# A change to a kernel

A Trainium2 kernel in raw Bass for eight cores. Each change is traced through the code before it is run; then its result is given, and at the end why.

## The reference

~~~python
import numpy as np
import jax
import jax.numpy as jnp
def _softmax(x, axis=-1):
    return jax.nn.softmax(x, axis=axis)
def _gelu(x):
    return jax.nn.gelu(x, approximate=True)
def _silu(x):
    return jax.nn.silu(x)
def _sigmoid(x):
    return jax.nn.sigmoid(x)
def _layernorm(x, axis=-1, eps=1e-5):
    m = jnp.mean(x, axis=axis, keepdims=True)
    v = jnp.var(x, axis=axis, keepdims=True)
    return (x - m) / jnp.sqrt(v + eps)
def _scatter_add(tgt, idx, src, axis=0):
    return tgt.at[idx].add(src)
def _segment_sum(src, seg, n):
    return jax.ops.segment_sum(src, seg, n)
kernel_name = 'mk_seq_preln_d1_jaxref_2048_3bf881'
def setup_inputs(seed: int = 0):
    np.random.seed(seed)
    _w = jnp.asarray
    def _L0_attn_setup():
        import jax, jax.numpy as jnp
        import numpy as np
        HIDDEN = 2048
        NUM_HEADS = 16
        HEAD_DIM = HIDDEN // NUM_HEADS
        RANK = 64
        BATCH = 1
        SEQ = 2048
        key = jax.random.key(seed)
        k1, k2, k3, k4, k5 = jax.random.split(key, 5)
        s_in = 0.02
        return {'hidden_states': jax.random.normal(k1, (BATCH, SEQ, HIDDEN), jnp.float32), 'Wq': jax.random.normal(k2, (RANK, HIDDEN), jnp.float32) * s_in, 'Wk': jax.random.normal(k3, (RANK, HIDDEN), jnp.float32) * s_in, 'Wv': jax.random.normal(k4, (HIDDEN, HIDDEN), jnp.float32) * s_in, 'Wo': jax.random.normal(k5, (HIDDEN, HIDDEN), jnp.float32) * s_in}
    _L0_attn_in = _L0_attn_setup()
    def _L0_ffn_setup():
        import jax, jax.numpy as jnp
        import numpy as np
        B, S, D, H = (4, 2048, 2048, 8192)
        def fwht(x):
            orig_shape = x.shape
            n = orig_shape[-1]
            x = x.reshape(-1, n)
            h = 1
            while h < n:
                xb = x.reshape(-1, n // (2 * h), 2, h)
                a = xb[:, :, 0, :]
                b = xb[:, :, 1, :]
                x = jnp.stack([a + b, a - b], axis=2).reshape(-1, n)
                h *= 2
            scale = jnp.asarray(1.0 / np.sqrt(n), dtype=x.dtype)
            return (x * scale).reshape(orig_shape)
        key = jax.random.key(seed)
        kx, k1, k2, k3 = jax.random.split(key, 4)
        x = jax.random.normal(kx, (B, S, D), dtype=jnp.float32)
        W1 = jax.random.normal(k1, (H, D), dtype=jnp.float32) * (1.0 / np.sqrt(D))
        W2 = jax.random.normal(k2, (D, H), dtype=jnp.float32) * (1.0 / np.sqrt(H))
        W3 = jax.random.normal(k3, (H, D), dtype=jnp.float32) * (1.0 / np.sqrt(D))
        return {'x': x, 'W1': W1, 'W2': W2, 'W3': W3}
    _L0_ffn_in = _L0_ffn_setup()
    _d = {
        "L0_attn_hidden_states": _L0_attn_in["hidden_states"],
        "L0_attn_Wq": _L0_attn_in["Wq"],
        "L0_attn_Wk": _L0_attn_in["Wk"],
        "L0_attn_Wv": _L0_attn_in["Wv"],
        "L0_attn_Wo": _L0_attn_in["Wo"],
        "L0_ffn_W1": _L0_ffn_in["W1"],
        "L0_ffn_W2": _L0_ffn_in["W2"],
        "L0_ffn_W3": _L0_ffn_in["W3"],
    }
    _x0 = _d["L0_attn_hidden_states"]
    _d["L0_attn_hidden_states"] = jax.random.normal(jax.random.fold_in(jax.random.key(seed), 1), (2, 4096, 2048), dtype=_x0.dtype)
    del _x0
    return _d
def reference(L0_attn_hidden_states, L0_attn_Wq, L0_attn_Wk, L0_attn_Wv, L0_attn_Wo, L0_ffn_W1, L0_ffn_W2, L0_ffn_W3):
    def _L0_attn_ref(hidden_states, Wq, Wk, Wv, Wo):
        import jax, jax.numpy as jnp
        import numpy as np
        HIDDEN = 2048
        NUM_HEADS = 16
        HEAD_DIM = HIDDEN // NUM_HEADS
        RANK = 64
        BATCH = 1
        SEQ = 2048
        b, s, _ = hidden_states.shape
        qf = hidden_states @ Wq.T
        kf = hidden_states @ Wk.T
        head_f = jnp.ones((NUM_HEADS, RANK), hidden_states.dtype)
        scores = jnp.einsum('hr,bir,bjr->bhij', head_f, qf, kf)
        attn = jax.nn.softmax(scores.astype(jnp.float32), axis=-1).astype(hidden_states.dtype)
        v = (hidden_states @ Wv.T).reshape(b, s, NUM_HEADS, HEAD_DIM).transpose(0, 2, 1, 3)
        out = jnp.einsum('bhij,bhjd->bhid', attn, v)
        out = out.transpose(0, 2, 1, 3).reshape(b, s, HIDDEN)
        return out @ Wo.T
    def _L0_ffn_ref(x, W1, W2, W3):
        import jax, jax.numpy as jnp
        import numpy as np
        B, S, D, H = (4, 2048, 2048, 8192)
        def fwht(x):
            orig_shape = x.shape
            n = orig_shape[-1]
            x = x.reshape(-1, n)
            h = 1
            while h < n:
                xb = x.reshape(-1, n // (2 * h), 2, h)
                a = xb[:, :, 0, :]
                b = xb[:, :, 1, :]
                x = jnp.stack([a + b, a - b], axis=2).reshape(-1, n)
                h *= 2
            scale = jnp.asarray(1.0 / np.sqrt(n), dtype=x.dtype)
            return (x * scale).reshape(orig_shape)
        up_gate = jnp.einsum('bsd,hd->bsh', x, W1)
        up_lin = jnp.einsum('bsd,hd->bsh', x, W3)
        hidden = jax.nn.silu(up_gate) * up_lin
        hidden = fwht(hidden)
        out = jnp.einsum('bsh,dh->bsd', hidden, W2)
        return out
    x = L0_attn_hidden_states
    x = x + _L0_attn_ref(_layernorm(x, axis=-1), L0_attn_Wq, L0_attn_Wk, L0_attn_Wv, L0_attn_Wo)
    x = x + _L0_ffn_ref(_layernorm(x, axis=-1), L0_ffn_W1, L0_ffn_W2, L0_ffn_W3)
    return x
~~~

## The kernel

This version passes the check below.

~~~python
import numpy as np
import ml_dtypes
import concourse.bass as bass
import concourse.mybir as mybir
from concourse.bass_utils import run_bass_kernel_spmd
from contextlib import ExitStack
F32 = mybir.dt.float32
BF16 = mybir.dt.bfloat16
U8 = mybir.dt.uint8
AF = mybir.ActivationFunctionType
ALU = mybir.AluOpType
AX = mybir.AxisListType.X
D = 2048
S = 4096
HD = 8192
NJ = S // 128
NG = NJ // 4
OWN = 1024
NI = OWN // 128
NA = HD // 128
EPS = 1e-5
FWHT_SCALE = 1.0 / float(np.sqrt(HD))
KB = 1024
UNITS = [(0, 0), (1, 0), (0, 1), (1, 1)] + [(a, tt) for a in range(2, NA) for tt in range(2)]
UNIT_OF = {at: u for u, at in enumerate(UNITS)}
def build_program():
    nc = bass.Bass("TRN2", target_bir_lowering=False)
    xT = nc.dram_tensor("xT", [NJ, 128, D], F32, kind="ExternalInput").ap()
    wqkH = nc.dram_tensor("wqkH", [128, 16 * 128], F32, kind="ExternalInput").ap()
    wvH = nc.dram_tensor("wvH", [16, 128, 16 * 128], F32, kind="ExternalInput").ap()
    woH = nc.dram_tensor("woH", [4, 128, 4 * D], F32, kind="ExternalInput").ap()
    w1H = nc.dram_tensor("w1H", [NA, 128, 16 * 128], F32, kind="ExternalInput").ap()
    w3H = nc.dram_tensor("w3H", [NA, 128, 16 * 128], F32, kind="ExternalInput").ap()
    w2H = nc.dram_tensor("w2H", [64, 128, 4 * 512], F32, kind="ExternalInput").ap()
    h128_in = nc.dram_tensor("h128", [128, 128], BF16, kind="ExternalInput").ap()
    h64p_in = nc.dram_tensor("h64p", [128, 128], BF16, kind="ExternalInput").ap()
    idt_in = nc.dram_tensor("idt", [128, 128], BF16, kind="ExternalInput").ap()
    out = nc.dram_tensor("out", [OWN, D], F32, kind="ExternalOutput").ap()
    x2_dram = nc.dram_tensor("x2_scratch", [OWN, D], F32, kind="Internal").ap()
    es = ExitStack()
    with es:
        def sb(name, shape, dtype):
            return es.enter_context(nc.sbuf_tensor(name, shape, dtype))
        def sem(name):
            return es.enter_context(nc.semaphore(name))
        def sems(name, n):
            return [sem(f"{name}{i}") for i in range(n)]
        idt = sb("idt_t", [128, 128], BF16)
        h128 = sb("h128_t", [128, 128], BF16)
        h64p = sb("h64p_t", [128, 128], BF16)
        onesf = sb("onesf", [128, 1], F32)
        eps_t = sb("eps_t", [128, 1], F32)
        bn = [sb(f"bn{i}", [128, 4, 6], F32) for i in range(2)]
        mv = sb("mv", [128, NJ, 2], F32)
        lnv = sb("lnv", [128, NJ], F32)
        rstd = sb("rstd", [128, NJ], F32)
        nmr = sb("nmr", [128, NJ], F32)
        mx = sb("mx", [128, 8, NG], F32)
        m_col = sb("m_col", [128, 8], F32)
        m_bf = sb("m_bf", [128, 8], BF16)
        linv = sb("linv", [128, 8], F32)
        pacc = sb("pacc", [128, 512], F32)
        ar = sb("arena", [128, 202 * KB], U8)
        R0, R1, R2, R3 = 0, 128 * KB, 160 * KB, 192 * KB
        def carve(off, dtype, *shape):
            nb = int(np.prod(shape)) * mybir.dt.size(dtype)
            ap = ar[:, off:off + nb].bitcast(dtype)
            if len(shape) == 2:
                ap = ap.rearrange("p (c t) -> p c t", c=shape[0], t=shape[1])
            if len(shape) == 3:
                ap = ap.rearrange("p (b c t) -> p b c t", b=shape[0], c=shape[1], t=shape[2])
            return ap
        y_tok = carve(R0, BF16, 4, NJ, 512)
        wo_sb = carve(R0, BF16, 16, D)
        u_sb = carve(R0 + 64 * KB, BF16, 16, OWN)
        y2n = [carve(R0 + (96 + 4 * i) * KB, BF16, 16, 128) for i in range(2)]
        xb = [carve(R0 + (104 + 8 * i) * KB, F32, 4, 512) for i in range(3)]
        hp = carve(R0, BF16, 64, OWN)
        pt = carve(R1, BF16, NJ, 512)
        wqk = carve(R1, BF16, 16, 128)
        y2 = carve(R1, BF16, 16, OWN)
        yT = [carve(R2 + 16 * KB * i, BF16, 16, 512) for i in range(2)]
        z_sb = carve(R2, BF16, 16, OWN)
        w1_sb = [carve(R2 + 8 * KB * i, BF16, 16, 128) for i in range(4)]
        w3_sb = [carve(R2 + 8 * KB * i + 4 * KB, BF16, 16, 128) for i in range(4)]
        w2_sb = [carve(R2 + 4 * KB * i if i < 8 else R1 + 4 * KB * (i - 8), BF16, 4, 512)
                 for i in range(16)]
        kf = carve(R3, BF16, S)
        qf = carve(R3 + 8 * KB, BF16, OWN)
        wv_sb = [carve(R3, BF16, 16, 128), carve(R3 + 4 * KB, BF16, 16, 128),
                 carve(R0 + 96 * KB, BF16, 16, 128), carve(R0 + 100 * KB, BF16, 16, 128)]
        sg = [carve(R3 + KB * i, BF16, 512) for i in range(4)]
        h1s = [carve(R3 + 4 * KB + 2 * KB * i, BF16, OWN) for i in range(2)]
        x3 = [carve(R3 + 2 * KB * i, F32, 512) for i in range(4)]
        pair = [es.enter_context(nc.psum_tensor(f"pp{i}", [128, 1024], F32)) for i in range(4)]
        bank = [pair[i // 2][:, (i % 2) * 512:(i % 2 + 1) * 512] for i in range(8)]
        bank_t = [b.bitcast(BF16).rearrange("p (c t) -> p c t", c=8, t=128) for b in bank]
        bank_bf = [b.bitcast(BF16) for b in bank]
        s_cst = sem("s_cst")
        s_idt = sem("s_idt")
        s_wqk = sem("s_wqk")
        s_x = sems("s_xld", NJ)
        s_bn = sem("s_bn")
        s_mv = sem("s_mv")
        s_rs = sem("s_rs")
        s_nmr = sem("s_nmr")
        s_nmD = sem("s_nmD")
        s_nmA = sem("s_nmA")
        s_T = sem("s_T")
        s_Te = sem("s_Te")
        s_K = sem("s_K")
        s_kf = sem("s_kf")
        s_S = sem("s_S")
        s_rm = sem("s_rm")
        s_mb = sem("s_mb")
        s_tr = sem("s_tr")
        s_aug = sem("s_aug")
        s_ST = sem("s_ST")
        s_exp = sem("s_exp")
        s_ay = sem("s_ay")
        s_z = sem("s_z")
        s_lred = sem("s_lred")
        s_l = sem("s_l")
        s_linv = sem("s_linv")
        s_wv = sems("s_wv", 4)
        s_v = sem("s_v")
        s_u = sem("s_u")
        s_wo = sems("s_wo", 4)
        s_wom = sem("s_wom")
        s_xb = sems("s_xb", 3)
        s_x2 = sem("s_x2")
        s_bn2 = sem("s_bn2")
        s_mv2 = sem("s_mv2")
        s_rs2 = sem("s_rs2")
        s_y2n = sem("s_y2n")
        s_xst = sems("s_xst", 3)
        s_T2 = sem("s_T2")
        s_y2e = sem("s_y2e")
        s_w1 = sems("s_w1_", 4)
        s_w3 = sems("s_w3_", 4)
        s_g = sem("s_g")
        s_lm = sem("s_lm")
        s_silu = sem("s_silu")
        s_hid = sem("s_hid")
        s_h = sem("s_h")
        s_h1e = sem("s_h1e")
        s_sc = sems("s_sc", 2)
        s_h64 = sem("s_h64")
        s_h2e = sem("s_h2e")
        s_w2 = sems("s_w2_", 16)
        s_w2m = sem("s_w2m")
        s_dn = sem("s_dn")
        s_x2l = sems("s_x2l", 4)
        s_x3 = sem("s_x3")
        s_out = sems("s_out", 4)
        N_CST = 3
        def kf_count(g):
            return g + 1 + min(g + 1, 2)
        def pool_program(e):
            def load_x(jc):
                e.dma_start(out=y_tok[:, :, jc, :],
                            in_=xT[jc, :, :].rearrange("p (b t) -> p b t", b=4, t=512)).then_inc(s_x[jc], 16)
            for jc in range(4):
                load_x(jc)
            e.dma_start(out=wqk.rearrange("p c q -> p (c q)"), in_=wqkH[:, :]).then_inc(s_wqk, 16)
            for jc in range(4, NJ):
                load_x(jc)
            def load_wv(i):
                e.dma_start(out=wv_sb[i % 4].rearrange("p c q -> p (c q)"),
                            in_=wvH[i, :, :]).then_inc(s_wv[i % 4], 16)
            def load_wo(q):
                e.dma_start(out=wo_sb[:, 4 * q:4 * q + 4, :].rearrange("p c o -> p (c o)"),
                            in_=woH[q, :, :]).then_inc(s_wo[q], 16)
            e.wait_ge(s_ST, 32)
            load_wv(0)
            load_wv(1)
            e.wait_ge(s_ay, 20)
            load_wo(0)
            load_wo(1)
            e.wait_ge(s_ay, 24)
            load_wo(2)
            load_wo(3)
            e.wait_ge(s_ay, 32)
            load_wv(2)
            load_wv(3)
            for i in range(4, 16):
                e.wait_ge(s_v, i - 3)
                load_wv(i)
            for a in range(NA):
                if a == 0:
                    e.wait_ge(s_v, 16)
                if a >= 4:
                    e.wait_ge(s_g, UNIT_OF[a - 4, 1] + 1)
                e.dma_start(out=w1_sb[a % 4].rearrange("p c q -> p (c q)"),
                            in_=w1H[a, :, :]).then_inc(s_w1[a % 4], 16)
                if a >= 4:
                    e.wait_ge(s_lm, UNIT_OF[a - 4, 1] + 1)
                e.dma_start(out=w3_sb[a % 4].rearrange("p c q -> p (c q)"),
                            in_=w3H[a, :, :]).then_inc(s_w3[a % 4], 16)
            for q in range(64):
                if q < 8:
                    if q % 2 == 0:
                        e.wait_ge(s_g, UNIT_OF[60 + q // 2, 1] + 1)
                    else:
                        e.wait_ge(s_lm, UNIT_OF[60 + q // 2, 1] + 1)
                elif q < 16:
                    e.wait_ge(s_lm, 128)
                else:
                    ob, bq = divmod(q, 16)
                    e.wait_ge(s_w2m, (2 * ob - 1) * 16 + bq + 1)
                e.dma_start(out=w2_sb[q % 16].rearrange("p c o -> p (c o)"),
                            in_=w2H[q, :, :]).then_inc(s_w2[q % 16], 16)
        def sp_program(e):
            e.dma_start(out=idt[:, :], in_=idt_in[:, :]).then_inc(s_idt, 16)
            e.dma_start(out=h128[:, :], in_=h128_in[:, :]).then_inc(s_idt, 16)
            e.dma_start(out=h64p[:, :], in_=h64p_in[:, :]).then_inc(s_idt, 16)
            def load_xb(ic):
                e.dma_start(out=xb[ic % 3].rearrange("p b t -> p (b t)"),
                            in_=xT[ic, :, :]).then_inc(s_xb[ic % 3], 16)
            e.wait_ge(s_ay, 32)
            for ic in range(3):
                load_xb(ic)
            for ic in range(NI):
                e.wait_ge(s_x2, 4 * ic + 4)
                e.dma_start(out=x2_dram[ic * 128:(ic + 1) * 128, :],
                            in_=xb[ic % 3].rearrange("p b t -> p (b t)")).then_inc(s_xst[ic % 3], 16)
                if ic + 3 < NI:
                    e.wait_ge(s_xst[ic % 3], 16 * (ic // 3 + 1))
                    e.wait_ge(s_y2n, ic + 1)
                    load_xb(ic + 3)
            e.wait_ge(s_xst[0], 48)
            e.wait_ge(s_xst[1], 48)
            e.wait_ge(s_xst[2], 32)
            e.wait_ge(s_wom, 32)
            e.wait_ge(s_y2n, NI)
            e.wait_ge(s_T2, 2 * NI)
            for a in range(NA):
                e.wait_ge(s_h1e, UNIT_OF[a, 1] + 1)
                for s in range(2):
                    e.dma_start(out=hp[s * 64 + a:s * 64 + a + 1, :, :],
                                in_=h1s[a % 2][s * 64:(s + 1) * 64, :]).then_inc(s_sc[a % 2], 16)
            e.wait_ge(s_sc[0], 32 * 32)
            e.wait_ge(s_sc[1], 32 * 32)
            e.wait_ge(s_h, 128)
            for n in range(32):
                p, tc = divmod(n, 4)
                ob, tg = divmod(p, 2)
                tch = tg * 4 + tc
                if n >= 4:
                    e.wait_ge(s_out[n % 4], 16 * (n // 4))
                e.dma_start(out=x3[n % 4],
                            in_=x2_dram[tch * 128:(tch + 1) * 128,
                                        ob * 512:(ob + 1) * 512]).then_inc(s_x2l[n % 4], 16)
            for k in range(4):
                e.wait_ge(s_out[k], 16 * 8)
        def act_program(e):
            def rs(jc):
                e.wait_ge(s_mv, jc + 1)
                e.activation(lnv[:, jc:jc + 1], mv[:, jc, 1:2], AF.Ln, bias=eps_t[:, :]).then_inc(s_rs, 1)
                e.wait_ge(s_rs, 2 * jc + 1)
                e.activation(rstd[:, jc:jc + 1], lnv[:, jc:jc + 1], AF.Exp, scale=-0.5).then_inc(s_rs, 1)
            def norm_act(jc):
                e.wait_ge(s_nmr, jc // 2 + 1)
                yv = y_tok[:, :, jc, :]
                e.activation(yv, yv, AF.Identity, bias=nmr[:, jc:jc + 1],
                             scale=rstd[:, jc:jc + 1]).then_inc(s_nmA, 1)
            def t_evict(jc):
                g, j4 = divmod(jc, 4)
                if g >= 2 and j4 == 0:
                    e.wait_ge(s_K, g - 1)
                for h in range(2):
                    n = 2 * jc + h
                    e.wait_ge(s_T, n + 1)
                    e.copy(yT[g % 2][:, 8 * h:8 * h + 8, j4 * 128:(j4 + 1) * 128],
                           bank_t[n % 4]).then_inc(s_Te, 1)
            def kf_evict(g):
                e.wait_ge(s_K, g + 1)
                if g < 2:
                    e.copy(qf[0:64, g * 512:(g + 1) * 512], bank[4][0:64, :]).then_inc(s_kf, 1)
                e.copy(kf[0:64, g * 512:(g + 1) * 512], bank[4][64:128, :]).then_inc(s_kf, 1)
            e.wait_ge(s_cst, N_CST)
            for jc in range(NJ):
                rs(jc)
                if jc >= 1 and (jc - 1) % 2 == 1:
                    norm_act(jc - 1)
                if jc >= 2:
                    t_evict(jc - 2)
                if jc % 4 == 2 and jc >= 4:
                    kf_evict(jc // 4 - 1)
            norm_act(NJ - 1)
            t_evict(NJ - 2)
            t_evict(NJ - 1)
            kf_evict(NG - 1)
            for hf in range(2):
                if hf == 1:
                    e.wait_ge(s_ay, 16)
                    e.wait_ge(s_lred, 8)
                for jp in range(16):
                    e.wait_ge(s_ST, 16 * hf + jp + 1)
                    e.activation(pt[:, 2 * jp:2 * jp + 2, :], pair[jp % 2][:, :],
                                 AF.Exp).then_inc(s_exp, 1)
                for dc in range(16):
                    e.wait_ge(s_ay, 16 * hf + dc + 1)
                    b = 4 + dc if dc < 4 else dc % 4
                    e.copy(z_sb[:, dc, hf * 512:(hf + 1) * 512], bank[b]).then_inc(s_z, 1)
            for i in range(16):
                e.wait_ge(s_v, i + 1)
                e.copy(u_sb[:, i, :], pair[i % 4][:, :]).then_inc(s_u, 1)
            def rs2(ic):
                e.wait_ge(s_mv2, ic + 1)
                e.activation(lnv[:, ic:ic + 1], mv[:, ic, 1:2], AF.Ln, bias=eps_t[:, :]).then_inc(s_rs2, 1)
                e.wait_ge(s_rs2, 2 * ic + 1)
                e.activation(rstd[:, ic:ic + 1], lnv[:, ic:ic + 1], AF.Exp, scale=-0.5).then_inc(s_rs2, 1)
            def y2_evict(ic):
                for h in range(2):
                    e.wait_ge(s_T2, 2 * ic + h + 1)
                    e.copy(y2[:, 8 * h:8 * h + 8, ic * 128:(ic + 1) * 128],
                           bank_t[6 + h]).then_inc(s_y2e, 1)
            rs2(0)
            for ic in range(1, NI):
                y2_evict(ic - 1)
                rs2(ic)
            def silu(u):
                e.wait_ge(s_g, u + 1)
                if u >= 4:
                    e.wait_ge(s_h, u - 3)
                e.activation(sg[u % 4], bank[u % 2], AF.Silu).then_inc(s_silu, 1)
            def h1_evict(u):
                a, tt = UNITS[u]
                e.wait_ge(s_h, u + 1)
                if a >= 2 and tt == 0:
                    e.wait_ge(s_sc[a % 2], 32 * (a // 2))
                e.copy(h1s[a % 2][:, tt * 512:(tt + 1) * 512], bank[4 + u % 2]).then_inc(s_h1e, 1)
            silu(0)
            y2_evict(NI - 1)
            for u in range(1, 128):
                silu(u)
                h1_evict(u - 1)
            h1_evict(127)
            for b in range(64):
                e.wait_ge(s_h64, b + 1)
                e.activation(hp[:, b, :], pair[2 + b % 2][:, :], AF.Copy,
                             scale=FWHT_SCALE).then_inc(s_h2e, 1)
            for n in range(32):
                p, tc = divmod(n, 4)
                ob, tg = divmod(p, 2)
                tch = tg * 4 + tc
                e.wait_ge(s_x3, n + 1)
                e.dma_start(out=out[tch * 128:(tch + 1) * 128, ob * 512:(ob + 1) * 512],
                            in_=x3[n % 4]).then_inc(s_out[n % 4], 16)
        def dve_program(e):
            e.memset(onesf[:, :], 1.0).then_inc(s_cst, 1)
            e.memset(eps_t[:, :], EPS).then_inc(s_cst, 1)
            e.memset(kf[64:65, :], 1.0).then_inc(s_cst, 1)
            def stats(jc):
                e.wait_ge(s_x[jc], 16)
                for b in range(4):
                    e.bn_stats(bn[jc % 2][:, b, :], y_tok[:, b, jc, :]).then_inc(s_bn, 1)
                e.wait_ge(s_bn, 4 * jc + 4)
                e.bn_aggr(mv[:, jc, :], bn[jc % 2][:, :, :]).then_inc(s_mv, 1)
            def norm(jc):
                e.wait_ge(s_rs, 2 * jc + 2)
                if jc % 2 == 0:
                    yv = y_tok[:, :, jc, :]
                    e.tensor_scalar(yv, yv, mv[:, jc, 0:1], rstd[:, jc:jc + 1],
                                    ALU.subtract, ALU.mult).then_inc(s_nmD, 1)
                else:
                    e.scalar_tensor_tensor(nmr[:, jc:jc + 1], mv[:, jc, 0:1], -1.0,
                                           rstd[:, jc:jc + 1], ALU.mult, ALU.mult).then_inc(s_nmr, 1)
            def row_max(n, ic, g, b):
                e.wait_ge(s_S, n + 1)
                e.reduce_max(mx[:, ic, g:g + 1], bank[b], axis=AX).then_inc(s_rm, 1)
            def max_row(hf, b):
                e.wait_ge(s_rm, 32 * hf + 32)
                e.reduce_max(m_col[:, 4 * hf:4 * hf + 4], mx[:, 4 * hf:4 * hf + 4, :],
                             axis=AX).then_inc(s_mb, 1)
                e.wait_ge(s_mb, 2 * hf + 1)
                e.tensor_copy(m_bf[:, 4 * hf:4 * hf + 4], m_col[:, 4 * hf:4 * hf + 4]).then_inc(s_mb, 1)
                e.wait_ge(s_tr, hf + 1)
                e.tensor_scalar_mul(qf[64:65, hf * 512:(hf + 1) * 512], bank_bf[b][0:1, 0:512],
                                    -1.0).then_inc(s_aug, 1)
            def l_reduce(hf, k):
                e.wait_ge(s_exp, 16 * hf + 16)
                if hf == 1:
                    e.wait_ge(s_l, 1)
                e.reduce_sum(pacc[:, 64 * k:64 * k + 64],
                             pt[:, :, 64 * k:64 * k + 64].rearrange("p j i -> p i j"),
                             axis=AX).then_inc(s_lred, 1)
            def l_inverse(hf):
                e.wait_ge(s_l, hf + 1)
                e.reciprocal(linv[:, 4 * hf:4 * hf + 4], bank[4][:, 0:4]).then_inc(s_linv, 1)
            for jc in range(NJ):
                stats(jc)
                if jc >= 1:
                    norm(jc - 1)
                if jc % 4 == 3 and jc >= 4:
                    for ic in range(4):
                        n = 4 * (jc // 4 - 1) + ic
                        row_max(n, ic, jc // 4 - 1, 5 + n % 3)
            norm(NJ - 1)
            for ic in range(4):
                n = 4 * (NG - 1) + ic
                row_max(n, ic, NG - 1, 5 + n % 3)
            max_row(0, 4)
            for k in range(8):
                for m in range(4 * k, 4 * k + 4):
                    row_max(32 + m, 4 + m // 8, m % 8, 4 + m % 4)
                l_reduce(0, k)
            max_row(1, 5)
            l_inverse(0)
            for k in range(8):
                l_reduce(1, k)
            l_inverse(1)
            def norm2(ic):
                e.wait_ge(s_rs2, 2 * ic + 2)
                if ic >= 2:
                    e.wait_ge(s_T2, 2 * (ic - 2) + 2)
                e.tensor_scalar(y2n[ic % 2].rearrange("p c t -> p (c t)"),
                                xb[ic % 3].rearrange("p b t -> p (b t)"),
                                mv[:, ic, 0:1], rstd[:, ic:ic + 1],
                                ALU.subtract, ALU.mult).then_inc(s_y2n, 1)
            e.wait_ge(s_v, 16)
            for ic in range(NI):
                e.wait_ge(s_xb[ic % 3], 16 * (ic // 3 + 1))
                for ob in range(4):
                    n = 4 * ic + ob
                    xv = xb[ic % 3][:, ob, :]
                    e.wait_ge(s_wom, n + 1)
                    if n == 0:
                        e.wait_ge(s_linv, 2)
                    e.scalar_tensor_tensor(xv, bank[n % 6], linv[:, ic:ic + 1], xv,
                                           ALU.mult, ALU.add).then_inc(s_x2, 1)
                    if ob == 0 and ic >= 1:
                        norm2(ic - 1)
                    e.wait_ge(s_x2, n + 1)
                    e.bn_stats(bn[ic % 2][:, ob, :], xv).then_inc(s_bn2, 1)
                e.wait_ge(s_bn2, 4 * ic + 4)
                e.bn_aggr(mv[:, ic, :], bn[ic % 2][:, :, :]).then_inc(s_mv2, 1)
            norm2(NI - 1)
            for u in range(128):
                e.wait_ge(s_silu, u + 1)
                e.wait_ge(s_lm, u + 1)
                e.tensor_tensor(sg[u % 4], sg[u % 4], bank[2 + u % 2], ALU.mult).then_inc(s_hid, 1)
            for n in range(32):
                p, tc = divmod(n, 4)
                e.wait_ge(s_dn, n + 1)
                e.wait_ge(s_x2l[n % 4], 16 * (n // 4 + 1))
                e.tensor_tensor(x3[n % 4], x3[n % 4], bank[4 * (p % 2) + tc], ALU.add).then_inc(s_x3, 1)
        def pe_program(e):
            def y_cols(jc, dc):
                return y_tok[:, dc // 4, jc, (dc % 4) * 128:(dc % 4 + 1) * 128]
            def transposes(jc):
                if jc % 2 == 0:
                    e.wait_ge(s_nmD, jc // 2 + 1)
                else:
                    e.wait_ge(s_nmA, jc // 2 + 1)
                for h in range(2):
                    n = 2 * jc + h
                    if n >= 4:
                        e.wait_ge(s_Te, n - 3)
                    for c in range(8):
                        mm = e.transpose(bank_t[n % 4][:, c, :], y_cols(jc, 8 * h + c), idt[:, :])
                    mm.then_inc(s_T, 1)
            def kq(g):
                if g == 0:
                    e.wait_ge(s_wqk, 16)
                else:
                    e.wait_ge(s_kf, kf_count(g - 1))
                e.wait_ge(s_Te, 8 * g + 8)
                for c in range(16):
                    mm = e.matmul(bank[4], wqk[:, c, :], yT[g % 2][:, c, :],
                                  start=(c == 0), stop=(c == 15))
                mm.then_inc(s_K, 1)
            def score(n, ii, j, b):
                e.matmul(bank[b], qf[0:64, ii * 128:(ii + 1) * 128], kf[0:64, j * 512:(j + 1) * 512],
                         start=True, stop=True).then_inc(s_S, 1)
            def scores0(g):
                e.wait_ge(s_kf, kf_count(g))
                for ic in range(4):
                    n = 4 * g + ic
                    if n >= 3:
                        e.wait_ge(s_rm, n - 2)
                    score(n, ic, g, 5 + n % 3)
            def max_transpose(hf, b):
                e.wait_ge(s_mb, 2 * hf + 2)
                for ic in range(4):
                    mm = e.transpose(bank_bf[b][0:1, ic * 128:(ic + 1) * 128],
                                     m_bf[:, 4 * hf + ic:4 * hf + ic + 1], idt[:, :])
                mm.then_inc(s_tr, 1)
            def scores_t(hf, jp):
                if jp >= 2:
                    e.wait_ge(s_exp, 16 * hf + jp - 1)
                for h in range(2):
                    jc = 2 * jp + h
                    mm = e.matmul(bank[2 * (jp % 2) + h], kf[0:65, jc * 128:(jc + 1) * 128],
                                  qf[0:65, hf * 512:(hf + 1) * 512], start=True, stop=True)
                mm.then_inc(s_ST, 1)
            def l_matmul(hf):
                e.wait_ge(s_lred, 8 * hf + 8)
                for ic in range(4):
                    mm = e.matmul(bank[4][:, ic:ic + 1], pacc[:, ic * 128:(ic + 1) * 128], onesf[:, :],
                                  start=True, stop=True)
                mm.then_inc(s_l, 1)
            e.wait_ge(s_idt, 48)
            for jc in range(NJ):
                transposes(jc)
                if jc % 4 == 1 and jc >= 4:
                    kq(jc // 4 - 1)
                if jc % 4 == 2 and jc >= 4:
                    scores0(jc // 4 - 1)
            kq(NG - 1)
            scores0(NG - 1)
            e.wait_ge(s_kf, kf_count(NG - 1))
            max_transpose(0, 4)
            for hf in range(2):
                e.wait_ge(s_aug, hf + 1)
                e.wait_ge(s_rm, 32 * hf + 32)
                if hf == 0:
                    e.wait_ge(s_Te, 64)
                else:
                    e.wait_ge(s_z, 14)
                scores_t(hf, 0)
                if hf == 1:
                    e.wait_ge(s_z, 16)
                    e.wait_ge(s_linv, 1)
                scores_t(hf, 1)
                for jp in range(16):
                    e.wait_ge(s_exp, 16 * hf + jp + 1)
                    for jc in (2 * jp, 2 * jp + 1):
                        for dc in range(4):
                            mm = e.matmul(bank[4 + dc], y_cols(jc, dc), pt[:, jc, :],
                                          start=(jc == 0), stop=(jc == NJ - 1))
                            if jc == NJ - 1:
                                mm.then_inc(s_ay, 1)
                    if jp + 2 < 16:
                        scores_t(hf, jp + 2)
                for dc in range(4, 16):
                    if dc >= 8:
                        e.wait_ge(s_z, 16 * hf + dc - 3)
                    for jc in range(NJ):
                        mm = e.matmul(bank[dc % 4], y_cols(jc, dc), pt[:, jc, :],
                                      start=(jc == 0), stop=(jc == NJ - 1))
                    mm.then_inc(s_ay, 1)
                    if hf == 0 and dc < 12:
                        for m in range(4 * (dc - 4), 4 * (dc - 4) + 4):
                            if m < 4:
                                e.wait_ge(s_z, m + 1)
                            else:
                                e.wait_ge(s_rm, 32 + m - 3)
                            score(32 + m, 4 + m // 8, m % 8, 4 + m % 4)
                    if hf == 0 and dc == 13:
                        e.wait_ge(s_rm, 64)
                        max_transpose(1, 5)
                    if dc == 13:
                        e.wait_ge(s_z, 16 * hf + 4)
                        l_matmul(hf)
            for i in range(16):
                e.wait_ge(s_wv[i % 4], 16 * (i // 4 + 1))
                if i == 2:
                    e.wait_ge(s_linv, 2)
                if i >= 4:
                    e.wait_ge(s_u, i - 3)
                for c in range(16):
                    if i == 0:
                        e.wait_ge(s_z, 16 + max(c + 1, 14))
                    if i == 1 and c == 0:
                        e.wait_ge(s_z, 32)
                    for hf in range(2):
                        mm = e.matmul(bank[2 * (i % 4) + hf], wv_sb[i % 4][:, c, :],
                                      z_sb[:, c, hf * 512:(hf + 1) * 512],
                                      start=(c == 0), stop=(c == 15))
                mm.then_inc(s_v, 1)
            def t2(ic):
                e.wait_ge(s_y2n, ic + 1)
                for h in range(2):
                    if ic >= 1:
                        e.wait_ge(s_y2e, 2 * (ic - 1) + h + 1)
                    for c in range(8):
                        mm = e.transpose(bank_t[6 + h][:, c, :], y2n[ic % 2][:, 8 * h + c, :], idt[:, :])
                    mm.then_inc(s_T2, 1)
            for ic in range(NI):
                for ob in range(4):
                    n = 4 * ic + ob
                    if n >= 6:
                        e.wait_ge(s_x2, n - 5)
                    for c in range(16):
                        if n == 0:
                            if c % 4 == 0:
                                e.wait_ge(s_wo[c // 4], 16)
                            e.wait_ge(s_u, max(c + 1, 13))
                        mm = e.matmul(bank[n % 6], u_sb[:, c, ic * 128:(ic + 1) * 128],
                                      wo_sb[:, c, ob * 512:(ob + 1) * 512],
                                      start=(c == 0), stop=(c == 15))
                    mm.then_inc(s_wom, 1)
                    if ob == 2 and ic >= 1:
                        t2(ic - 1)
            def had128(u):
                e.wait_ge(s_hid, u + 1)
                if u >= 2:
                    e.wait_ge(s_h1e, u - 1)
                e.matmul(bank[4 + u % 2], h128[:, :], sg[u % 4], start=True, stop=True).then_inc(s_h, 1)
            for u in range(128):
                a, tt = UNITS[u]
                e.wait_ge(s_w1[a % 4], 16 * (a // 4 + 1))
                e.wait_ge(s_y2e, 8 * tt + 8)
                if u < 2:
                    e.wait_ge(s_x2, 31 + u)
                else:
                    e.wait_ge(s_silu, u - 1)
                for c in range(16):
                    mm = e.matmul(bank[u % 2], w1_sb[a % 4][:, c, :], y2[:, c, tt * 512:(tt + 1) * 512],
                                  start=(c == 0), stop=(c == 15))
                mm.then_inc(s_g, 1)
                if u >= 1:
                    had128(u - 1)
                e.wait_ge(s_w3[a % 4], 16 * (a // 4 + 1))
                if u >= 2:
                    e.wait_ge(s_hid, u - 1)
                for c in range(16):
                    mm = e.matmul(bank[2 + u % 2], w3_sb[a % 4][:, c, :], y2[:, c, tt * 512:(tt + 1) * 512],
                                  start=(c == 0), stop=(c == 15))
                mm.then_inc(s_lm, 1)
                if u == 0:
                    t2(NI - 1)
            had128(127)
            def had64(b):
                if b >= 2:
                    e.wait_ge(s_h2e, b - 1)
                for h in range(2):
                    mm = e.matmul(bank[4 + 2 * (b % 2) + h], h64p[:, :], hp[:, b, h * 512:(h + 1) * 512],
                                  start=True, stop=True)
                mm.then_inc(s_h64, 1)
            e.wait_ge(s_sc[0], 32 * 32)
            e.wait_ge(s_sc[1], 32 * 32)
            e.wait_ge(s_silu, 128)
            e.wait_ge(s_hid, 128)
            e.wait_ge(s_h1e, 128)
            had64(0)
            had64(1)
            for p in range(8):
                ob, tg = divmod(p, 2)
                for b in range(64):
                    q = 16 * ob + b // 4
                    if b % 4 == 0:
                        e.wait_ge(s_w2[q % 16], 16 * (ob + 1))
                    if p == 0:
                        e.wait_ge(s_h2e, b + 1)
                    if p == 1 and b == 0:
                        e.wait_ge(s_h2e, 64)
                    for tc in range(4):
                        if p >= 2 and b == 0:
                            e.wait_ge(s_x3, 4 * (p - 2) + tc + 1)
                        mm = e.matmul(bank[4 * (p % 2) + tc],
                                      hp[:, b, (4 * tg + tc) * 128:(4 * tg + tc + 1) * 128],
                                      w2_sb[q % 16][:, b % 4, :], start=(b == 0), stop=(b == 63))
                        if b == 63:
                            mm.then_inc(s_dn, 1)
                    if b % 4 == 3 and b != 63:
                        mm.then_inc(s_w2m, 1)
                    if p == 0 and b + 2 < 64:
                        had64(b + 2)
        with nc.Block() as block:
            block.gpsimd(pool_program)
            block.sync(sp_program)
            block.scalar(act_program)
            block.vector(dve_program)
            block.tensor(pe_program)
    return nc
def _hadamard(n):
    h = np.array([[1.0]], dtype=np.float32)
    while h.shape[0] < n:
        h = np.block([[h, h], [h, -h]])
    return h
def prep_inputs(L0_attn_hidden_states, L0_attn_Wq, L0_attn_Wk, L0_attn_Wv,
                L0_attn_Wo, L0_ffn_W1, L0_ffn_W2, L0_ffn_W3):
    x = np.asarray(L0_attn_hidden_states)
    wqkT = np.concatenate([np.asarray(L0_attn_Wq), np.asarray(L0_attn_Wk)], axis=0).T
    wvT = np.asarray(L0_attn_Wv).T
    woT = np.asarray(L0_attn_Wo).T
    w1T = np.asarray(L0_ffn_W1).T
    w3T = np.asarray(L0_ffn_W3).T
    w2T = np.asarray(L0_ffn_W2).T
    base = {
        "wqkH": np.ascontiguousarray(
            wqkT.reshape(16, 128, 128).transpose(1, 0, 2).reshape(128, 16 * 128)),
        "wvH": np.ascontiguousarray(
            wvT.reshape(16, 128, 16, 128).transpose(2, 1, 0, 3).reshape(16, 128, 16 * 128)),
        "woH": np.ascontiguousarray(
            woT.reshape(4, 4, 128, D).transpose(0, 2, 1, 3).reshape(4, 128, 4 * D)),
        "w1H": np.ascontiguousarray(
            w1T.reshape(16, 128, NA, 128).transpose(2, 1, 0, 3).reshape(NA, 128, 16 * 128)),
        "w3H": np.ascontiguousarray(
            w3T.reshape(16, 128, NA, 128).transpose(2, 1, 0, 3).reshape(NA, 128, 16 * 128)),
        "w2H": np.ascontiguousarray(
            w2T.reshape(64, 2, 16, 4, 4, 512).transpose(4, 2, 1, 0, 3, 5).reshape(64, 128, 4 * 512)),
        "idt": np.eye(128, dtype=ml_dtypes.bfloat16),
        "h128": _hadamard(128).astype(ml_dtypes.bfloat16),
    }
    h64 = _hadamard(64)
    h64p = np.zeros((128, 128), dtype=np.float32)
    h64p[0:64, 0:64] = h64
    h64p[64:128, 64:128] = h64
    base["h64p"] = h64p.astype(ml_dtypes.bfloat16)
    in_maps = []
    for core in range(8):
        b, r = core // 4, core % 4
        m = dict(base)
        m["xT"] = np.ascontiguousarray(np.roll(x[b], -r * OWN, axis=0).reshape(NJ, 128, D))
        in_maps.append(m)
    return in_maps
def kernel(**inputs):
    in_maps = prep_inputs(**inputs)
    nc = build_program()
    res = run_bass_kernel_spmd(nc, in_maps, core_ids=list(range(8)))
    out = np.empty((2, S, D), dtype=np.float32)
    for core in range(8):
        b, r = core // 4, core % 4
        out[b, r * OWN:(r + 1) * OWN, :] = res.results[core]["out"]
    return out
~~~

## The check

Each version is built for the chip and then run in the instruction-level simulator with its race detector on. The run must end, and the outputs must be finite and agree with the reference within bounds. A version can fail by a data race, a semaphore race, a deadlock, NaN or inf, wrong values, a read of memory that it has not written, or a refusal by the build. The simulator fills memory that was never written with NaN and refuses most reads of bytes that still belong to an earlier tile.

## Change 1, to the kernel above

~~~diff
--- before.py
+++ after.py
@@ -147,6 +147,7 @@
         s_sc = sems("s_sc", 2)
         s_h64 = sem("s_h64")
         s_h2e = sem("s_h2e")
+        s_h2d = sem("s_h2d")
         s_w2 = sems("s_w2_", 16)
         s_w2m = sem("s_w2m")
         s_dn = sem("s_dn")
@@ -337,9 +338,10 @@
                 silu(u)
                 h1_evict(u - 1)
             h1_evict(127)
-            for b in range(64):
-                e.wait_ge(s_h64, b + 1)
-                e.activation(hp[:, b, :], pair[2 + b % 2][:, :], AF.Copy,
+            for t in range(64):
+                k, h = divmod(t, 2)
+                e.wait_ge(s_h64, 4 * t + 4)
+                e.activation(hp[:, 2 * k, h * 512:(h + 1) * 512], bank[4 + 2 * (t % 2)], AF.Copy,
                              scale=FWHT_SCALE).then_inc(s_h2e, 1)
             for n in range(32):
                 p, tc = divmod(n, 4)
@@ -441,6 +443,11 @@
                 e.wait_ge(s_silu, u + 1)
                 e.wait_ge(s_lm, u + 1)
                 e.tensor_tensor(sg[u % 4], sg[u % 4], bank[2 + u % 2], ALU.mult).then_inc(s_hid, 1)
+            for t in range(64):
+                k, h = divmod(t, 2)
+                e.wait_ge(s_h64, 4 * t + 4)
+                e.tensor_scalar_mul(hp[:, 2 * k + 1, h * 512:(h + 1) * 512],
+                                    bank[5 + 2 * (t % 2)], FWHT_SCALE).then_inc(s_h2d, 1)
             for n in range(32):
                 p, tc = divmod(n, 4)
                 e.wait_ge(s_dn, n + 1)
@@ -623,13 +630,23 @@
                 if u == 0:
                     t2(NI - 1)
             had128(127)
-            def had64(b):
-                if b >= 2:
-                    e.wait_ge(s_h2e, b - 1)
-                for h in range(2):
-                    mm = e.matmul(bank[4 + 2 * (b % 2) + h], h64p[:, :], hp[:, b, h * 512:(h + 1) * 512],
-                                  start=True, stop=True)
-                mm.then_inc(s_h64, 1)
+            def had64(t):
+                k, h = divmod(t, 2)
+                if t >= 2:
+                    e.wait_ge(s_h2e, t - 1)
+                    e.wait_ge(s_h2d, t - 1)
+                bank_a = bank[4 + 2 * (t % 2)]
+                bank_b = bank[5 + 2 * (t % 2)]
+                cols = slice(h * 512, (h + 1) * 512)
+                lo, hi = slice(0, 64), slice(64, 128)
+                e.matmul(bank_a[lo, :], h64p[lo, 0:64], hp[lo, 2 * k, cols],
+                         start=True, stop=True).then_inc(s_h64, 1)
+                e.matmul(bank_b[lo, :], h64p[hi, 64:128], hp[hi, 2 * k + 1, cols],
+                         start=True, stop=True).then_inc(s_h64, 1)
+                e.matmul(bank_a[hi, :], h64p[lo, 0:64], hp[lo, 2 * k + 1, cols],
+                         start=True, stop=True).then_inc(s_h64, 1)
+                e.matmul(bank_b[hi, :], h64p[hi, 64:128], hp[hi, 2 * k, cols],
+                         start=True, stop=True).then_inc(s_h64, 1)
             e.wait_ge(s_sc[0], 32 * 32)
             e.wait_ge(s_sc[1], 32 * 32)
             e.wait_ge(s_silu, 128)
@@ -643,10 +660,13 @@
                     q = 16 * ob + b // 4
                     if b % 4 == 0:
                         e.wait_ge(s_w2[q % 16], 16 * (ob + 1))
-                    if p == 0:
+                    if p == 0 and b % 2 == 0:
                         e.wait_ge(s_h2e, b + 1)
+                    if p == 0 and b % 2 == 1:
+                        e.wait_ge(s_h2d, b)
                     if p == 1 and b == 0:
                         e.wait_ge(s_h2e, 64)
+                        e.wait_ge(s_h2d, 64)
                     for tc in range(4):
                         if p >= 2 and b == 0:
                             e.wait_ge(s_x3, 4 * (p - 2) + tc + 1)
@@ -671,6 +691,15 @@
     while h.shape[0] < n:
         h = np.block([[h, h], [h, -h]])
     return h
+def _down_rows():
+    rows = np.empty((64, 128), dtype=np.int64)
+    a = np.arange(64) * 128
+    for k in range(32):
+        rows[2 * k, 0:64] = a + 2 * k
+        rows[2 * k, 64:128] = a + 2 * k + 1
+        rows[2 * k + 1, 0:64] = a + 64 + 2 * k + 1
+        rows[2 * k + 1, 64:128] = a + 64 + 2 * k
+    return rows
 def prep_inputs(L0_attn_hidden_states, L0_attn_Wq, L0_attn_Wk, L0_attn_Wv,
                 L0_attn_Wo, L0_ffn_W1, L0_ffn_W2, L0_ffn_W3):
     x = np.asarray(L0_attn_hidden_states)
@@ -692,7 +721,7 @@
         "w3H": np.ascontiguousarray(
             w3T.reshape(16, 128, NA, 128).transpose(2, 1, 0, 3).reshape(NA, 128, 16 * 128)),
         "w2H": np.ascontiguousarray(
-            w2T.reshape(64, 2, 16, 4, 4, 512).transpose(4, 2, 1, 0, 3, 5).reshape(64, 128, 4 * 512)),
+            w2T[_down_rows()].reshape(16, 4, 128, 4, 512).transpose(3, 0, 2, 1, 4).reshape(64, 128, 4 * 512)),
         "idt": np.eye(128, dtype=ml_dtypes.bfloat16),
         "h128": _hadamard(128).astype(ml_dtypes.bfloat16),
     }
~~~

### Trace

1. The hunks in order.
 - One new semaphore, `s_h2d`.
 - ACT's final-Hadamard eviction: 64 trips on `[128, 512]` pieces. It reads `bank[4 + 2*(t%2)]`, writes `hp[:, 2k, half h]`, increments `s_h2e`.
 - DVE gains 64 trips before the output adds. They read `bank[5 + 2*(t%2)]`, write `hp[:, 2k+1, half h]`, increment `s_h2d`.
 - PE `had64(t)`: four 64x64 matmuls over banks 4..7, each incrementing `s_h64`, with waits on `s_h2e` and `s_h2d`.
 - PE down projection: even `b` waits `s_h2e`, odd `b` waits `s_h2d`, and `p == 1` waits for 64 of both.
 - Host: `_down_rows` and a new `w2H` reordering.

2. Semaphore count. The list grows by one name. The large groups are 32 (`s_xld`), 16 (`s_w2_`) and a number of fours; the total is well below the 256 that the Trainium skill's overview gives. No SBUF or PSUM is added.

3. Operands of the matmuls. `h64p[lo, 0:64]` and `hp[lo, 2*k, cols]` start at partition 0. `h64p[hi, 64:128]` and `hp[hi, ...]` start at partition 64. Contraction is 64 in all four, and the moving size is 512 fp32 columns, one bank. Outputs start at partition 0 or 64. The Trainium skill's TensorE page takes the tile row from the inputs' start partition and the column from the output's, at 0/32/64/96, so the tiles are (0,0), (64,0), (0,64), (64,64). All four are legal. Slicing an already sliced bank is the form `bank[4][0:64, :]` already has.

4. Do two row tiles meet in one bank? The PSUM page warns that different row tiles may not write one bank together. `bank_a[lo, :]` and `bank_a[hi, :]` both come from inputs at `lo`; `bank_b[lo, :]` and `bank_b[hi, :]` both come from inputs at `hi`. So bank_a sees only row tile 0 and bank_b only row tile 64; within a bank the two are different column tiles on disjoint partitions. For t=0 the banks are 4 and 5, for t=1 they are 6 and 7, for t=2 again 4 and 5. `start=True` clears only the quadrants each output covers: 0-1 or 2-3. That closes.

5. Who used banks 4..7 before? Banks 4 and 5 held `had128` results; PE waits `s_h1e` 128 before `had64(0)`. Banks 6 and 7 held `t2` transposes; PE waited `s_y2e` 16 in the first `tt = 1` unit. The down matmuls at p=0 use banks 0..3, freed by `e.wait_ge(s_silu, 128)` and `e.wait_ge(s_hid, 128)`. Nothing old remains.

6. Bank reuse. `had64(2)` waits `s_h2e >= 1` and `s_h2d >= 1`: both evictions of t=0. `had64(32)` waits 31 of each, so trips 0..30, and t=30 was the last to use banks 4 and 5. `had64(63)` waits 62, covering t=61. ACT reads only even banks and DVE only odd ones, so the two engines never share a bank.

7. Is the in-place write safe? `had64(t)` reads all of `hp[:, 2k:2k+2, half h]` across its four matmuls; ACT overwrites block 2k and DVE block 2k+1. In particular the fourth matmul reads `hp[hi, 2k]`, which ACT overwrites. Both engines wait `s_h64 >= 4t+4`: 4 at t=0, 128 at t=31, 256 at t=63. Could increments of `had64(t+1)` fill the count early? All increments are from PE matmuls, and the TensorE page says matmuls start and complete in program order, row tiles included; so 4t+4 is met exactly by trip t's fourth. Trip t+1 reads the other half of the columns or the next pair of blocks, so it does not overlap trip t's writes.

8. Who wrote `hp` first? SP's scatter, and PE waits `s_sc[0]` and `s_sc[1]` for the full 1024 before `had64(0)`. ACT and DVE inherit that through `s_h64`. Every (pair, half) is read once and written back once: k runs 0..31, h 0..1.

9. The down waits look short. For even b, `s_h2e >= b+1` covers trips 0..b, and t=b is k=b/2 with h=0 only. Is half 1 missing? At p=0, `ob, tg = 0, 0`, so the read columns are `tc*128` with tc 0..3, columns 0..511: only half 0. For b=0 it is 1, for b=62 it is 63 (t=62). For odd b, `s_h2d >= b`: b=1 needs trip 0, b=33 needs trip 32, b=63 needs trip 62. Each is exactly the trip that wrote half 0 of that block. At p=1 the read is columns 512..1023, and the waits for 64 on both semaphores cover them all; they also free banks 4..7 for p=1.

10. Deadlock. Trips 0 and 1 are issued ahead, then `had64(b + 2)` at the end of down block b. Block 62 needs trip 62, issued after block 60. Block 63 needs trip 62 also. Trip 63 is issued after block 61 and needs trip 61's evictions, which need only `s_h64` 248, already issued. ACT reaches its loop after `h1_evict(127)`, DVE after the last `s_hid`. DVE's output adds now come after its 64 trips, but PE does not wait on `s_x3` until p=2, and p=0 and p=1 do not need them. `s_w2m` and `s_dn` still hang on the down matmul's `mm`; `had64` has no outer `mm` to disturb.

11. New neighbours on DVE. The last `tensor_tensor` writes `sg`; the first new `tensor_scalar_mul` reads bank 5 and writes `hp`, so no same-engine dependence exists. It has one PSUM input, an immediate and a bf16 SBUF output, which is legal. After the 64th trip the x3 adds touch other memory.

12. Values. After the evictions, block 2k holds at lo the result of s=0, b'=2k, and at hi s=0, b'=2k+1. Block 2k+1 holds at lo s=1, b'=2k+1, and at hi s=1, b'=2k. The feature is `a*128 + s*64 + b'`. `_down_rows` gives `a+2k`, `a+2k+1`, `a+64+2k+1`, `a+64+2k`: all four agree. `reshape(16, 4, 128, 4, 512).transpose(3, 0, 2, 1, 4)` gives (ob, b//4, partition, b%4, column), which matches `q = 16*ob + b//4` and `w2_sb[...][:, b % 4, :]`. Both diagonal blocks of `h64p` are the 64-point matrix, and both evictions apply `FWHT_SCALE` once.

13. Weighing. No fault was found. The riskiest new access is the crosswise in-place write of `hp` while PE row tiles run concurrently; `e.wait_ge(s_h64, 4 * t + 4)` on both engines closes it. The second is two row tiles in one bank, closed by splitting bank_a and bank_b by row half. The forecast is a pass, with a small remainder for the builder's or detector's treatment of the (64,0) and (0,64) tiles.

Verdict before the run: it passes the check (chance of passing: 88 in 100).

### Result

The version passed the check. It also gave the right result on a Trainium2 chip.

## Why change 1 passed

A near version gave wrong values:

~~~text
output 0 (2, 4096, 2048): relative error 4.875e+01 (under 2e-2 is asked for); farthest at (0, 3716, 121): 678.8909912109375 for 8.92747688293457
~~~

From that version to this one:

~~~diff
--- before.py
+++ after.py
@@ -341,6 +341,7 @@
             for t in range(64):
                 k, h = divmod(t, 2)
-                e.wait_ge(s_h64, 2 * t + 2)
-                e.copy(hp[:, 2 * k, h * 512:(h + 1) * 512], bank[4 + 2 * (t % 2)]).then_inc(s_h2e, 1)
+                e.wait_ge(s_h64, 4 * t + 4)
+                e.activation(hp[:, 2 * k, h * 512:(h + 1) * 512], bank[4 + 2 * (t % 2)], AF.Copy,
+                             scale=FWHT_SCALE).then_inc(s_h2e, 1)
             for n in range(32):
                 p, tc = divmod(n, 4)
@@ -445,7 +446,7 @@
             for t in range(64):
                 k, h = divmod(t, 2)
-                e.wait_ge(s_h64, 2 * t + 2)
-                e.tensor_copy(hp[:, 2 * k + 1, h * 512:(h + 1) * 512],
-                              bank[5 + 2 * (t % 2)]).then_inc(s_h2d, 1)
+                e.wait_ge(s_h64, 4 * t + 4)
+                e.tensor_scalar_mul(hp[:, 2 * k + 1, h * 512:(h + 1) * 512],
+                                    bank[5 + 2 * (t % 2)], FWHT_SCALE).then_inc(s_h2d, 1)
             for n in range(32):
                 p, tc = divmod(n, 4)
@@ -639,6 +640,8 @@
                 cols = slice(h * 512, (h + 1) * 512)
                 lo, hi = slice(0, 64), slice(64, 128)
-                e.matmul(bank_a[lo, :], h64p[lo, 0:64], hp[lo, 2 * k, cols], start=True, stop=True)
-                e.matmul(bank_b[lo, :], h64p[hi, 64:128], hp[hi, 2 * k + 1, cols], start=True, stop=True)
+                e.matmul(bank_a[lo, :], h64p[lo, 0:64], hp[lo, 2 * k, cols],
+                         start=True, stop=True).then_inc(s_h64, 1)
+                e.matmul(bank_b[lo, :], h64p[hi, 64:128], hp[hi, 2 * k + 1, cols],
+                         start=True, stop=True).then_inc(s_h64, 1)
                 e.matmul(bank_a[hi, :], h64p[lo, 0:64], hp[lo, 2 * k + 1, cols],
                          start=True, stop=True).then_inc(s_h64, 1)
~~~

The final Hadamard makes four 64-row pieces per trip, which two 128-row evictions write back over `hp`, and each piece must be scaled by `FWHT_SCALE` exactly once. `h64p` holds unscaled ±1 blocks, so the scale exists only in the two evictions: `AF.Copy, scale=FWHT_SCALE` on ACT for even blocks and `bank[5 + 2 * (t % 2)], FWHT_SCALE` on DVE for odd blocks.

The near version evicted with `e.copy` and `e.tensor_copy`, dropping the factor 1/sqrt(8192), so the FFN term came out about 90.5 times too large. The message fits: an excess of about 89.5 FFN terms gives a relative error of 48.75 if the term is about 0.54 of the output norm. At the named element, (678.89 - 8.93) / 89.5 gives a term of about 7.5.

The near version also incremented `s_h64` on the last two matmuls only and waited for `2 * t + 2`. By the Trainium skill's TensorE page matmuls complete in program order, so that count still means trip t is finished; those lines do not explain the message. In the passing version `4 * t + 4` guards the in-place write, and bank_a and bank_b keep the two row tiles in separate banks. The rule that decides the values comes from the code.

The trace in hindsight. The forecast was right. Step 12 decided the point that the near version missed: both evictions apply `FWHT_SCALE` once, and the row order of `_down_rows` agrees with the pieces. Steps 4, 6 and 7 close the bank, reuse and in-place risks. Recounted: 4t+4 gives 128 at t=31 and 256 at t=63; `had64(63)` waits for 62, which covers t=61; block 62 needs `s_h2e` 63. Step 3 is inexact in one detail: the moving operand `hp` is bf16, and the 512 fp32 columns that fill one bank are the output's; its conclusion holds. The result settles the remainder left in step 13, the treatment of the (64,0) and (0,64) tiles: build, detector and chip all accepted them.

To carry over. When a change rewrites the evictions of an unscaled transform, check that every evicting engine still applies the normalising scale exactly once. When it also splits the matmul into row tiles, check that two row tiles of one tiling mode do not write the same PSUM bank and quadrant without a wait or an explicit drain between them.
